# A change to a kernel

A Trainium2 kernel in Tile. Each change is traced through the code before it is run; then its result is given, and at the end why.

## The inputs

From the reference program:

~~~python
kernel_name = 'mk_pixart_seq_d1_seqx_r2_67aa4b'
~~~

The reference program's inputs, by name, type and shape:

~~~text
x: float32 [16, 1024, 512]
ctx_1024: float32 [16, 64, 512]
cond_1024: float32 [16, 512]
L0_xcond_Wq: float32 [512, 512]
L0_xcond_bq: float32 [512]
L0_xcond_Wkv: float32 [512, 1024]
L0_xcond_bkv: float32 [1024]
L0_xcond_Wp: float32 [512, 512]
L0_xcond_bp: float32 [512]
L0_xcond_Wss_q: float32 [512, 1024]
L0_xcond_bss_q: float32 [1024]
L0_xcond_Wss_kv: float32 [512, 1024]
L0_xcond_bss_kv: float32 [1024]
~~~

## The kernel

This version passes the check below.

~~~python
import math
from contextlib import ExitStack
import concourse.bass as bass
import concourse.tile as tile
from concourse import mybir
from concourse._compat import with_exitstack
from concourse.masks import make_identity
F32 = mybir.dt.float32
AF = mybir.ActivationFunctionType
ALU = mybir.AluOpType
AX = mybir.AxisListType
PSUM = bass.MemoryType.PSUM
P = 128
EPS = 1e-5
@with_exitstack
def cross_attention_block(
    ctx: ExitStack,
    tc: tile.TileContext,
    x: bass.AP,
    context: bass.AP,
    cond: bass.AP,
    w_q: bass.AP,
    b_q: bass.AP,
    w_kv: bass.AP,
    b_kv: bass.AP,
    w_p: bass.AP,
    b_p: bass.AP,
    w_ss_q: bass.AP,
    b_ss_q: bass.AP,
    w_ss_kv: bass.AP,
    b_ss_kv: bass.AP,
    out: bass.AP,
):
    nc = tc.nc
    B, LQ, H = x.shape
    LKV = context.shape[1]
    NH = 16
    DH = H // NH
    NC = H // P
    HPC = P // DH
    TB = 512
    NT = TB // P
    BPB = LQ // TB
    NB = B * BPB
    NJ = TB // 32
    SCALE = 1.0 / math.sqrt(DH)
    assert H == 512 and 2 * LKV == P and BPB == 2 and NC == 4 and HPC == 4 and B == 16
    const = ctx.enter_context(tc.tile_pool(name="const", bufs=1))
    xpool = ctx.enter_context(tc.tile_pool(name="xpool", bufs=6))
    hpool = ctx.enter_context(tc.tile_pool(name="hpool", bufs=2))
    qpool = ctx.enter_context(tc.tile_pool(name="qpool", bufs=1))
    big = ctx.enter_context(tc.tile_pool(name="big", bufs=4))
    rpool = ctx.enter_context(tc.tile_pool(name="rpool", bufs=2))
    opool = ctx.enter_context(tc.tile_pool(name="opool", bufs=3))
    obpool = ctx.enter_context(tc.tile_pool(name="obpool", bufs=3))
    kvpool = ctx.enter_context(tc.tile_pool(name="kvpool", bufs=1))
    small = ctx.enter_context(tc.tile_pool(name="small", bufs=3))
    ps_s = ctx.enter_context(tc.tile_pool(name="ps_s", bufs=2, space=PSUM))
    ps_m = ctx.enter_context(tc.tile_pool(name="ps_m", bufs=4, space=PSUM))
    ctx.enter_context(tc.manual_schedule())
    def bank(name):
        return ps_m.tile([P, TB], F32, tag="mm", name=name)
    c_sb = const.tile([B, H], F32, name="c_sb")
    nc.sync.dma_start(c_sb, cond)
    NBR = 6 * NC
    brow = const.tile([NBR, P], F32, name="brow")
    at = 0
    for src, n in ((b_ss_q, 2 * NC), (b_ss_kv, 2 * NC), (b_q, NC), (b_kv[0:H], NC)):
        nc.sync.dma_start(brow[at : at + n, :], src.rearrange("(r f) -> r f", f=P))
        at += n
    ctx_tiles, x_tiles = {}, {}
    def load_context(b):
        t = kvpool.tile([P, H], F32, tag="ctx", name=f"ctx_{b}", bufs=2)
        nc.sync.dma_start(t, context[b : b + 2].rearrange("b k h -> (b k) h"))
        ctx_tiles[b] = t
    def load_x(i):
        b, s = divmod(i, BPB)
        t = xpool.tile([P, NT, H], F32, tag="x", name=f"x_{i}")
        nc.sync.dma_start(t, x[b, s * TB : (s + 1) * TB, :].rearrange("(t p) h -> p t h", p=P))
        x_tiles[i] = t
    load_context(0)
    w_ss = {}
    for name, w, eng in (("kv", w_ss_kv, nc.scalar), ("q", w_ss_q, nc.sync)):
        for j in range(2):
            t = big.tile([P, NC, H], F32, tag="big", name=f"wss_{name}_{j}")
            eng.dma_start(t, w[:, j * H : (j + 1) * H].rearrange("(c p) o -> p c o", p=P))
            w_ss[name, j] = t
    load_x(0)
    w_kv_sb = const.tile([P, NC, 2 * H], F32, name="w_kv_sb")
    nc.scalar.dma_start(w_kv_sb, w_kv.rearrange("(c p) o -> p c o", p=P))
    w_q_sb = const.tile([P, NC, H], F32, name="w_q_sb")
    nc.sync.dma_start(w_q_sb, w_q.rearrange("(c p) o -> p c o", p=P))
    load_x(1)
    b_v_sb = const.tile([P, H], F32, name="b_v_sb")
    nc.scalar.dma_start(b_v_sb, b_kv[H : 2 * H].rearrange("(o h) -> o h", o=1).to_broadcast([P, H]))
    b_p_sb = const.tile([P, H], F32, name="b_p_sb")
    nc.scalar.dma_start(b_p_sb, b_p.rearrange("(o h) -> o h", o=1).to_broadcast([P, H]))
    w_p_sb = const.tile([P, NC, H], F32, name="w_p_sb")
    nc.scalar.dma_start(w_p_sb, w_p.rearrange("(c p) o -> p c o", p=P))
    for i in range(2, 5):
        load_x(i)
    ident = const.tile([P, P], F32, name="ident")
    make_identity(nc, ident)
    eps_sb = const.tile([P, 1], F32, name="eps_sb")
    nc.vector.memset(eps_sb, EPS)
    fold = const.tile([P, 2, 32], F32, name="fold")
    nc.vector.memset(fold, 0.0)
    for g in range(4):
        rows = slice(32 * g, 32 * g + 32)
        nc.vector.tensor_copy(fold[rows, g // 2, :], ident[rows, rows])
    pb = bank("pb")
    nc.tensor.transpose(pb[:, :NBR], brow, ident[:NBR, :NBR])
    bias_t = const.tile([P, NBR], F32, name="bias_t")
    nc.vector.tensor_copy(bias_t, pb[:, :NBR])
    bq_t = bias_t[:, 4 * NC : 5 * NC]
    bk_t = bias_t[:, 5 * NC : 6 * NC]
    silu = const.tile([B, H], F32, name="silu")
    nc.scalar.activation(silu, c_sb, AF.Exp, scale=-1.0)
    nc.vector.tensor_scalar_add(silu, silu, 1.0)
    nc.vector.reciprocal(silu, silu)
    nc.vector.tensor_mul(silu, silu, c_sb)
    pc = bank("pc")
    for c in range(NC):
        nc.tensor.transpose(
            pc[:, c * B : (c + 1) * B], silu[:, c * P : (c + 1) * P], ident[:B, :B]
        )
    silu_t = const.tile([P, NC, B], F32, name="silu_t")
    nc.vector.tensor_copy(silu_t.rearrange("p c b -> p (c b)"), pc[:, : NC * B])
    ss = {}
    def scale_shift(name, off):
        W = 2 * P
        pss = bank(f"pss_{name}")
        for c in range(NC):
            for p in range(4):
                nc.tensor.matmul(
                    pss[32 * p : 32 * p + B, :W],
                    lhsT=silu_t[:, c, :],
                    rhs=w_ss[name, p // 2][:, c, (p % 2) * W : (p % 2 + 1) * W],
                    start=(c == 0),
                    stop=(c == NC - 1),
                )
        rows = const.tile([P, W], F32, name=f"ssr_{name}")
        nc.vector.memset(rows, 0.0)
        for p in range(4):
            nc.vector.tensor_copy(rows[32 * p : 32 * p + B, :], pss[32 * p : 32 * p + B, :W])
        pst = bank(f"pst_{name}")
        for s in range(2):
            nc.tensor.transpose(pst[:, s * P : (s + 1) * P], rows[:, s * P : (s + 1) * P], ident)
        t = const.tile([P, 2 * NC, B], F32, name=f"ss_{name}")
        nc.vector.tensor_tensor(
            t.rearrange("f (p s) b -> f s p b", s=2),
            pst[:, : 2 * P].rearrange("f (s p b) -> f s p b", s=2, p=4)[:, :, :, :B],
            bias_t[:, off : off + 2 * NC]
            .rearrange("f (p s) -> f s p", s=2)
            .unsqueeze(3)
            .to_broadcast([P, 2, 4, B]),
            ALU.add,
        )
        nc.vector.tensor_scalar_add(t[:, :NC, :], t[:, :NC, :], 1.0)
        ss[name] = t
    def stats_rows(rows, mv, at):
        for j, r in enumerate(rows):
            bs = small.tile([P, 6], F32, tag="bs", name="bs")
            nc.vector.bn_stats(bs, r)
            nc.vector.bn_aggr(mv[:, at + j, :], bs)
    def rstd_of(mv, n, tag):
        rstd = small.tile([P, 2, n], F32, tag=f"rstd{tag}", name=f"rstd{tag}")
        nc.scalar.activation(rstd[:, 0, :], mv[:, :, 1], AF.Sqrt, bias=eps_sb)
        nc.vector.reciprocal(rstd[:, 0, :], rstd[:, 0, :])
        nc.vector.scalar_tensor_tensor(
            rstd[:, 1, :], mv[:, :, 0], -1.0, rstd[:, 0, :], ALU.mult, ALU.mult
        )
        return rstd
    q_mv, q_rstd, kv_rstd = {}, {}, {}
    def q_stats(i):
        b, s = divmod(i, BPB)
        if s == 0:
            q_mv[b] = small.tile([P, BPB * NT, 2], F32, tag="mvq", name=f"mvq_{b}")
        stats_rows([x_tiles[i][:, t, :] for t in range(NT)], q_mv[b], s * NT)
        if s == BPB - 1:
            q_rstd[b] = rstd_of(q_mv.pop(b), BPB * NT, "q")
    def kv_stats(b):
        mv = small.tile([P, 1, 2], F32, tag="mvk", name=f"mvk_{b}")
        stats_rows([ctx_tiles[b]], mv, 0)
        kv_rstd[b] = rstd_of(mv, 1, "k")
    def normalise(dst, src, rstd, j):
        nc.scalar.activation(
            dst, src, AF.Identity, bias=rstd[:, 1, j : j + 1], scale=rstd[:, 0, j : j + 1]
        )
    h_tiles = {}
    def hidden(i):
        b, s = divmod(i, BPB)
        h = hpool.tile([P, NT, H], F32, tag="h", name=f"h_{i}")
        for t in range(NT):
            normalise(h[:, t, :], x_tiles[i][:, t, :], q_rstd[b], s * NT + t)
            nc.gpsimd.tensor_add(x_tiles[i][:, t, :], x_tiles[i][:, t, :], b_p_sb)
        h_tiles[i] = h
    k_tiles, v_tiles, xk_tiles = {}, {}, {}
    def context_features(b):
        hk = kvpool.tile([P, H], F32, tag="hk", name=f"hk_{b}")
        normalise(hk, ctx_tiles.pop(b), kv_rstd.pop(b), 0)
        pt = bank(f"pkt_{b}")
        for c in range(NC):
            nc.tensor.transpose(pt[:, c * P : (c + 1) * P], hk[:, c * P : (c + 1) * P], ident)
        xk = kvpool.tile([P, NC, P], F32, tag="xk", name=f"xk_{b}")
        sk = ss["kv"]
        for c in range(NC):
            for j in range(2):
                at = c * P + j * LKV
                nc.scalar.activation(
                    xk[:, c, j * LKV : (j + 1) * LKV],
                    pt[:, at : at + LKV],
                    AF.Identity,
                    scale=sk[:, c, b + j : b + j + 1],
                    bias=sk[:, NC + c, b + j : b + j + 1],
                )
        xk_tiles[b] = xk
    def keys(b):
        xk = xk_tiles[b]
        pk = bank(f"pk_{b}")
        for o in range(NC):
            for c in range(NC):
                nc.tensor.matmul(
                    pk[:, o * P : (o + 1) * P],
                    lhsT=w_kv_sb[:, c, o * P : (o + 1) * P],
                    rhs=xk[:, c, :],
                    start=(c == 0),
                    stop=(c == NC - 1),
                )
        kt = kvpool.tile([P, NC, P], F32, tag="kt", name=f"kt_{b}", bufs=2)
        nc.vector.tensor_tensor(
            kt,
            pk.rearrange("p (c k) -> p c k", c=NC),
            bk_t.unsqueeze(2).to_broadcast([P, NC, P]),
            ALU.add,
        )
        for j in range(2):
            k_tiles[b + j] = kt[:, :, j * LKV : (j + 1) * LKV]
    def values(b):
        xk = xk_tiles.pop(b)
        pv = bank(f"pv_{b}")
        for c in range(NC):
            nc.tensor.matmul(
                pv,
                lhsT=xk[:, c, :],
                rhs=w_kv_sb[:, c, H : 2 * H],
                start=(c == 0),
                stop=(c == NC - 1),
            )
        for j in range(2):
            vt = kvpool.tile([P, 2, P], F32, tag="vt", name=f"vt_{b + j}", bufs=4)
            src = slice(j * LKV, (j + 1) * LKV)
            for n in range(2):
                nc.vector.tensor_tensor(
                    vt[n * LKV : (n + 1) * LKV],
                    pv[src].rearrange("p (u n f) -> p n u f", u=2, n=2)[:, n],
                    b_v_sb[src].rearrange("p (u n f) -> p n u f", u=2, n=2)[:, n],
                    ALU.add,
                )
            v_tiles[b + j] = vt
    xt_tiles, qt_tiles = {}, {}
    def features(i):
        b = i // BPB
        h = h_tiles.pop(i)
        sq = ss["q"]
        xt = qpool.tile([P, NC, TB], F32, tag="xt", name=f"xt_{i}")
        for c in range(NC):
            pt = bank(f"pxt_{i}_{c}")
            for t in range(NT):
                nc.tensor.transpose(
                    pt[:, t * P : (t + 1) * P], h[:, t, c * P : (c + 1) * P], ident
                )
            nc.scalar.activation(
                xt[:, c, :],
                pt,
                AF.Identity,
                bias=sq[:, NC + c, b : b + 1],
                scale=sq[:, c, b : b + 1],
            )
        xt_tiles[i] = xt
    def queries(i, o):
        xt = xt_tiles[i]
        if o == 0:
            qt_tiles[i] = qpool.tile([P, NC, TB], F32, tag="qt", name=f"qt_{i}")
        pq = bank(f"pq_{i}_{o}")
        for c in range(NC):
            nc.tensor.matmul(
                pq,
                lhsT=w_q_sb[:, c, o * P : (o + 1) * P],
                rhs=xt[:, c, :],
                start=(c == 0),
                stop=(c == NC - 1),
            )
        nc.scalar.activation(qt_tiles[i][:, o, :], pq, AF.Identity, bias=bq_t[:, o : o + 1])
    halves = {}
    def scores(i, u):
        kt, qt = k_tiles[i // BPB], qt_tiles[i]
        pss = []
        for e in range(2):
            pss.append(ps_s.tile([P, 2, TB], F32, tag="s", name=f"ps_{i}_{u}_{e}"))
        for n in range(2):
            for r in range(HPC):
                rows = slice(32 * r, 32 * r + 32)
                nc.tensor.matmul(
                    pss[r // 2][n * LKV : (n + 1) * LKV, r % 2, :],
                    lhsT=kt[rows, 2 * u + n, :],
                    rhs=qt[rows, 2 * u + n, :],
                    start=True,
                    stop=True,
                )
        m = small.tile([P, HPC, NJ], F32, tag="m", name=f"m_{i}_{u}")
        s_sb = big.tile([P, HPC, TB], F32, tag="big", name=f"s_{i}_{u}")
        for e in range(2):
            nc.vector.tensor_reduce(
                m[:, 2 * e : 2 * e + 2, :],
                pss[e].rearrange("p r (j a) -> p r j a", a=32),
                AX.X,
                ALU.max,
                apply_transpose=True,
            )
        for e in (1, 0):
            nc.scalar.copy(s_sb[:, 2 * e : 2 * e + 2, :], pss[e])
        halves[i, u] = {"m": m, "p": s_sb}
    def shift(i, u):
        d = halves[i, u]
        m, s_sb = d.pop("m"), d["p"]
        other = small.tile([P, HPC, NJ], F32, tag="mo", name=f"mo_{i}_{u}")
        for g in range(4):
            nc.scalar.copy(
                other[32 * (g ^ 1) : 32 * (g ^ 1) + 32], m[32 * g : 32 * g + 32]
            )
        nc.vector.tensor_max(m, m, other)
        mb = big.tile([P, HPC, TB], F32, tag="big", name=f"mb_{i}_{u}")
        nc.vector.transpose(
            mb.rearrange("p r q -> p (r q)"),
            m.rearrange("p r j -> p (r j)").unsqueeze(2).to_broadcast([P, HPC * NJ, 32]),
        )
        nc.gpsimd.tensor_tensor(s_sb, s_sb, mb, ALU.subtract)
    def weights(i, u):
        p = halves[i, u]["p"]
        nc.scalar.activation(p, p, AF.Exp, scale=SCALE)
    def sums(i, u):
        d = halves[i, u]
        l = small.tile([P, HPC, NJ], F32, tag="l", name=f"l_{i}_{u}")
        nc.vector.tensor_reduce(
            l,
            d["p"].rearrange("p r (j a) -> p r j a", a=32),
            AX.X,
            ALU.add,
            apply_transpose=True,
        )
        d["l"] = l
    def inverses(i, u):
        d = halves[i, u]
        l = d.pop("l")
        pl = bank(f"pl_{i}_{u}")
        for n in range(2):
            for r in range(HPC):
                nc.tensor.matmul(
                    pl[32 * r : 32 * r + 32, n * NJ : (n + 1) * NJ],
                    lhsT=fold[:, n, :],
                    rhs=l[:, r, :],
                    start=True,
                    stop=True,
                )
        v = small.tile([P, 2 * NJ], F32, tag="v", name=f"v_{i}_{u}")
        nc.vector.reciprocal(v, pl[:, : 2 * NJ])
        vb = rpool.tile([P, 2, TB], F32, tag="vb", name=f"vb_{i}_{u}")
        nc.vector.transpose(
            vb.rearrange("p n q -> p (n q)"),
            v.unsqueeze(2).to_broadcast([P, 2 * NJ, 32]),
        )
        d["vb"] = vb
    ot_tiles = {}
    def mix(i, u):
        d = halves.pop((i, u))
        p, vb, vt = d["p"], d["vb"], v_tiles[i // BPB]
        po = [bank(f"po_{i}_{u}_{n}") for n in range(2)]
        for r in range(HPC):
            for n in range(2):
                rows = slice(n * LKV, (n + 1) * LKV)
                nc.tensor.matmul(
                    po[n][32 * r : 32 * r + 32, :],
                    lhsT=vt[rows, u, 32 * r : 32 * r + 32],
                    rhs=p[rows, r, :],
                    start=True,
                    stop=True,
                )
        ot = opool.tile([P, 2, TB], F32, tag="ot", name=f"ot_{i}_{u}")
        for n in range(2):
            nc.vector.tensor_mul(ot[:, n, :], po[n], vb[:, n, :])
        ot_tiles[i, u] = ot
    def project(i, t):
        b, s = divmod(i, BPB)
        pp = bank(f"pp_{i}_{t}")
        for c in range(NC):
            nc.tensor.matmul(
                pp,
                lhsT=ot_tiles[i, c // 2][:, c % 2, t * P : (t + 1) * P],
                rhs=w_p_sb[:, c, :],
                start=(c == 0),
                stop=(c == NC - 1),
            )
        ob = obpool.tile([P, H], F32, tag="ob", name=f"ob_{i}_{t}")
        nc.vector.tensor_add(ob, pp, x_tiles[i][:, t, :])
        at_row = s * TB + t * P
        nc.sync.dma_start(out[b, at_row : at_row + P, :], ob)
        if t == NT - 1:
            x_tiles.pop(i)
    scale_shift("kv", 2 * NC)
    kv_stats(0)
    context_features(0)
    scale_shift("q", 0)
    q_stats(0)
    q_stats(1)
    hidden(0)
    features(0)
    keys(0)
    values(0)
    for i in range(NB + 1):
        now, last, nxt = i < NB, i > 0, i + 1 < NB
        if now:
            if i % 4 == 0 and i // 2 + 2 < B:
                load_context(i // 2 + 2)
            queries(i, 0)
        if last:
            sums(i - 1, 1)
            inverses(i - 1, 1)
        if nxt:
            hidden(i + 1)
        if now:
            queries(i, 1)
            scores(i, 0)
        if last:
            mix(i - 1, 1)
        if now:
            shift(i, 0)
            queries(i, 2)
            if i % 2 == 0 and i + 3 < NB:
                q_stats(i + 2)
                q_stats(i + 3)
            queries(i, 3)
            weights(i, 0)
            scores(i, 1)
        if last:
            project(i - 1, 0)
        if now:
            sums(i, 0)
            shift(i, 1)
        if last:
            project(i - 1, 1)
        if nxt:
            features(i + 1)
        if now:
            inverses(i, 0)
            weights(i, 1)
        if last:
            project(i - 1, 2)
        if now and i % 4 == 2 and i // 2 + 1 < B:
            kv_stats(i // 2 + 1)
            context_features(i // 2 + 1)
        if now and i % 4 == 3 and i // 2 + 1 < B:
            keys(i // 2 + 1)
            values(i // 2 + 1)
        if last:
            project(i - 1, 3)
        if now:
            mix(i, 0)
            if i + 5 < NB:
                load_x(i + 5)
_INS = [
    "x",
    "ctx_1024",
    "cond_1024",
    "L0_xcond_Wq",
    "L0_xcond_bq",
    "L0_xcond_Wkv",
    "L0_xcond_bkv",
    "L0_xcond_Wp",
    "L0_xcond_bp",
    "L0_xcond_Wss_q",
    "L0_xcond_bss_q",
    "L0_xcond_Wss_kv",
    "L0_xcond_bss_kv",
]
_OUTS = [((16, 1024, 512), "float32")]
def kernel(**inputs):
    import numpy as _np
    import concourse.bacc as _bacc
    import concourse.tile as _tile
    from concourse import mybir as _mybir
    from concourse.bass_utils import run_bass_kernel_spmd as _run
    nc = _bacc.Bacc("TRN2", target_bir_lowering=False, num_devices=1)
    arrays, args = {}, []
    for name in _INS:
        a = _np.ascontiguousarray(inputs[name])
        arrays[f"in_{name}_dram"] = a
        args.append(nc.dram_tensor(f"in_{name}_dram", a.shape, _mybir.dt.from_np(a.dtype), kind="ExternalInput").ap())
    for i, (shape, dtype) in enumerate(_OUTS):
        dt = _mybir.dt.from_np(_np.dtype(dtype))
        args.append(nc.dram_tensor(f"out_{i}_dram", shape, dt, kind="ExternalOutput").ap())
    with _tile.TileContext(nc) as tc:
        cross_attention_block(tc, *args)
    r = _run(nc, [arrays], core_ids=[0])
    return r.results[0]["out_0_dram"]
~~~

## The check

Each version is built for the chip and then run in the instruction-level simulator with its race detector on. The run must end, and the outputs must be finite and agree with the reference within bounds. A version can fail by a data race, a semaphore race, a deadlock, NaN or inf, wrong values, a read of memory that it has not written, or a refusal by the build. The simulator fills memory that was never written with NaN and refuses most reads of bytes that still belong to an earlier tile. Tile gives a tile its slot at its first write; tiles of one tag take their slots in the order in which the code first writes them, while other ready work may be reordered; a deadlock over slots is found when the kernel is built.

## Change 1, to the kernel above

~~~diff
--- before.py
+++ after.py
@@ -6,6 +6,7 @@
 from concourse._compat import with_exitstack
 from concourse.masks import make_identity
 F32 = mybir.dt.float32
+I32 = mybir.dt.int32
 AF = mybir.ActivationFunctionType
 ALU = mybir.AluOpType
 AX = mybir.AxisListType
@@ -42,16 +43,18 @@
     NT = TB // P
     BPB = LQ // TB
     NB = B * BPB
-    NJ = TB // 32
+    UQ = TB // 2
+    NJ = UQ // 32
+    HK = LKV // 2
     SCALE = 1.0 / math.sqrt(DH)
     assert H == 512 and 2 * LKV == P and BPB == 2 and NC == 4 and HPC == 4 and B == 16
     const = ctx.enter_context(tc.tile_pool(name="const", bufs=1))
     xpool = ctx.enter_context(tc.tile_pool(name="xpool", bufs=6))
-    hpool = ctx.enter_context(tc.tile_pool(name="hpool", bufs=2))
-    qpool = ctx.enter_context(tc.tile_pool(name="qpool", bufs=1))
-    big = ctx.enter_context(tc.tile_pool(name="big", bufs=4))
+    hpool = ctx.enter_context(tc.tile_pool(name="hpool", bufs=1))
+    qpool = ctx.enter_context(tc.tile_pool(name="qpool", bufs=2))
+    big = ctx.enter_context(tc.tile_pool(name="big", bufs=3))
     rpool = ctx.enter_context(tc.tile_pool(name="rpool", bufs=2))
-    opool = ctx.enter_context(tc.tile_pool(name="opool", bufs=3))
+    opool = ctx.enter_context(tc.tile_pool(name="opool", bufs=2))
     obpool = ctx.enter_context(tc.tile_pool(name="obpool", bufs=3))
     kvpool = ctx.enter_context(tc.tile_pool(name="kvpool", bufs=1))
     small = ctx.enter_context(tc.tile_pool(name="small", bufs=3))
@@ -70,7 +73,7 @@
         at += n
     ctx_tiles, x_tiles = {}, {}
     def load_context(b):
-        t = kvpool.tile([P, H], F32, tag="ctx", name=f"ctx_{b}", bufs=2)
+        t = kvpool.tile([P, H], F32, tag="ctx", name=f"ctx_{b}")
         nc.sync.dma_start(t, context[b : b + 2].rearrange("b k h -> (b k) h"))
         ctx_tiles[b] = t
     def load_x(i):
@@ -82,7 +85,8 @@
     w_ss = {}
     for name, w, eng in (("kv", w_ss_kv, nc.scalar), ("q", w_ss_q, nc.sync)):
         for j in range(2):
-            t = big.tile([P, NC, H], F32, tag="big", name=f"wss_{name}_{j}")
+            pool, tag = (big, "big") if name == "kv" else (xpool, "x")
+            t = pool.tile([P, NC, H], F32, tag=tag, name=f"wss_{name}_{j}")
             eng.dma_start(t, w[:, j * H : (j + 1) * H].rearrange("(c p) o -> p c o", p=P))
             w_ss[name, j] = t
     load_x(0)
@@ -91,23 +95,20 @@
     w_q_sb = const.tile([P, NC, H], F32, name="w_q_sb")
     nc.sync.dma_start(w_q_sb, w_q.rearrange("(c p) o -> p c o", p=P))
     load_x(1)
-    b_v_sb = const.tile([P, H], F32, name="b_v_sb")
-    nc.scalar.dma_start(b_v_sb, b_kv[H : 2 * H].rearrange("(o h) -> o h", o=1).to_broadcast([P, H]))
+    b_v_sb = const.tile([P, P], F32, name="b_v_sb")
+    for c in range(NC):
+        nc.scalar.dma_start(
+            b_v_sb[c * 32 : (c + 1) * 32, :],
+            b_kv[H + c * P : H + (c + 1) * P].rearrange("(o h) -> o h", o=1).to_broadcast([32, P]),
+        )
     b_p_sb = const.tile([P, H], F32, name="b_p_sb")
     nc.scalar.dma_start(b_p_sb, b_p.rearrange("(o h) -> o h", o=1).to_broadcast([P, H]))
     w_p_sb = const.tile([P, NC, H], F32, name="w_p_sb")
     nc.scalar.dma_start(w_p_sb, w_p.rearrange("(c p) o -> p c o", p=P))
-    for i in range(2, 5):
+    for i in range(2, 4):
         load_x(i)
     ident = const.tile([P, P], F32, name="ident")
     make_identity(nc, ident)
-    eps_sb = const.tile([P, 1], F32, name="eps_sb")
-    nc.vector.memset(eps_sb, EPS)
-    fold = const.tile([P, 2, 32], F32, name="fold")
-    nc.vector.memset(fold, 0.0)
-    for g in range(4):
-        rows = slice(32 * g, 32 * g + 32)
-        nc.vector.tensor_copy(fold[rows, g // 2, :], ident[rows, rows])
     pb = bank("pb")
     nc.tensor.transpose(pb[:, :NBR], brow, ident[:NBR, :NBR])
     bias_t = const.tile([P, NBR], F32, name="bias_t")
@@ -158,47 +159,60 @@
         )
         nc.vector.tensor_scalar_add(t[:, :NC, :], t[:, :NC, :], 1.0)
         ss[name] = t
-    def stats_rows(rows, mv, at):
+    def stats_rows(rows, tag):
+        mv = small.tile([P, len(rows), 2], F32, tag=f"mv{tag}", name=f"mv{tag}")
         for j, r in enumerate(rows):
             bs = small.tile([P, 6], F32, tag="bs", name="bs")
             nc.vector.bn_stats(bs, r)
-            nc.vector.bn_aggr(mv[:, at + j, :], bs)
+            nc.vector.bn_aggr(mv[:, j, :], bs)
+        return mv
     def rstd_of(mv, n, tag):
         rstd = small.tile([P, 2, n], F32, tag=f"rstd{tag}", name=f"rstd{tag}")
-        nc.scalar.activation(rstd[:, 0, :], mv[:, :, 1], AF.Sqrt, bias=eps_sb)
-        nc.vector.reciprocal(rstd[:, 0, :], rstd[:, 0, :])
+        tmp = small.tile([P, 2, n], F32, tag=f"newton{tag}", name=f"newton{tag}")
+        y, v, t = rstd[:, 0, :], tmp[:, 0, :], tmp[:, 1, :]
+        nc.vector.tensor_scalar_add(v, mv[:, :, 1], EPS)
+        nc.vector.tensor_single_scalar(
+            y.bitcast(I32), v.bitcast(I32), 1, op=ALU.arith_shift_right
+        )
+        nc.vector.tensor_scalar(
+            y.bitcast(I32), y.bitcast(I32), -1, 0x5F3759DF, ALU.mult, ALU.add
+        )
+        for _ in range(3):
+            nc.vector.scalar_tensor_tensor(t, y, -0.5, y, ALU.mult, ALU.mult)
+            nc.vector.tensor_mul(t, t, v)
+            nc.vector.scalar_tensor_tensor(y, t, 1.5, y, ALU.add, ALU.mult)
         nc.vector.scalar_tensor_tensor(
-            rstd[:, 1, :], mv[:, :, 0], -1.0, rstd[:, 0, :], ALU.mult, ALU.mult
+            rstd[:, 1, :], mv[:, :, 0], -1.0, y, ALU.mult, ALU.mult
         )
         return rstd
     q_mv, q_rstd, kv_rstd = {}, {}, {}
     def q_stats(i):
-        b, s = divmod(i, BPB)
-        if s == 0:
-            q_mv[b] = small.tile([P, BPB * NT, 2], F32, tag="mvq", name=f"mvq_{b}")
-        stats_rows([x_tiles[i][:, t, :] for t in range(NT)], q_mv[b], s * NT)
-        if s == BPB - 1:
-            q_rstd[b] = rstd_of(q_mv.pop(b), BPB * NT, "q")
+        q_mv[i] = stats_rows([x_tiles[i][:, t, :] for t in range(NT)], "q")
+    def q_scale(i):
+        q_rstd[i] = rstd_of(q_mv.pop(i), NT, "q")
     def kv_stats(b):
-        mv = small.tile([P, 1, 2], F32, tag="mvk", name=f"mvk_{b}")
-        stats_rows([ctx_tiles[b]], mv, 0)
-        kv_rstd[b] = rstd_of(mv, 1, "k")
+        kv_rstd[b] = rstd_of(stats_rows([ctx_tiles[b]], "k"), 1, "k")
     def normalise(dst, src, rstd, j):
         nc.scalar.activation(
             dst, src, AF.Identity, bias=rstd[:, 1, j : j + 1], scale=rstd[:, 0, j : j + 1]
         )
     h_tiles = {}
     def hidden(i):
-        b, s = divmod(i, BPB)
         h = hpool.tile([P, NT, H], F32, tag="h", name=f"h_{i}")
+        rstd = q_rstd.pop(i)
         for t in range(NT):
-            normalise(h[:, t, :], x_tiles[i][:, t, :], q_rstd[b], s * NT + t)
+            normalise(h[:, t, :], x_tiles[i][:, t, :], rstd, t)
+        h_tiles[i] = h
+    def residual(i):
+        for t in range(NT):
             nc.gpsimd.tensor_add(x_tiles[i][:, t, :], x_tiles[i][:, t, :], b_p_sb)
-        h_tiles[i] = h
-    k_tiles, v_tiles, xk_tiles = {}, {}, {}
-    def context_features(b):
+    k_tiles, v_tiles, xk_tiles, hk_tiles = {}, {}, {}, {}
+    def context_hidden(b):
         hk = kvpool.tile([P, H], F32, tag="hk", name=f"hk_{b}")
         normalise(hk, ctx_tiles.pop(b), kv_rstd.pop(b), 0)
+        hk_tiles[b] = hk
+    def context_features(b):
+        hk = hk_tiles.pop(b)
         pt = bank(f"pkt_{b}")
         for c in range(NC):
             nc.tensor.transpose(pt[:, c * P : (c + 1) * P], hk[:, c * P : (c + 1) * P], ident)
@@ -238,32 +252,31 @@
             k_tiles[b + j] = kt[:, :, j * LKV : (j + 1) * LKV]
     def values(b):
         xk = xk_tiles.pop(b)
-        pv = bank(f"pv_{b}")
-        for c in range(NC):
-            nc.tensor.matmul(
-                pv,
-                lhsT=xk[:, c, :],
-                rhs=w_kv_sb[:, c, H : 2 * H],
-                start=(c == 0),
-                stop=(c == NC - 1),
-            )
+        pv = bank(f"pv_{b}").rearrange("p (j z f) -> p j z f", j=2, z=2)
+        for j in range(2):
+            for z in range(2):
+                at = j * LKV + z * HK
+                for k in range(NC):
+                    for c in range(NC):
+                        nc.tensor.matmul(
+                            pv[c * 32 : (c + 1) * 32, j, z, :],
+                            lhsT=xk[:, k, at : at + HK],
+                            rhs=w_kv_sb[:, k, H + c * P : H + (c + 1) * P],
+                            start=(k == 0),
+                            stop=(k == NC - 1),
+                        )
         for j in range(2):
             vt = kvpool.tile([P, 2, P], F32, tag="vt", name=f"vt_{b + j}", bufs=4)
-            src = slice(j * LKV, (j + 1) * LKV)
-            for n in range(2):
-                nc.vector.tensor_tensor(
-                    vt[n * LKV : (n + 1) * LKV],
-                    pv[src].rearrange("p (u n f) -> p n u f", u=2, n=2)[:, n],
-                    b_v_sb[src].rearrange("p (u n f) -> p n u f", u=2, n=2)[:, n],
-                    ALU.add,
-                )
+            nc.vector.tensor_tensor(
+                vt, pv[:, j], b_v_sb.unsqueeze(1).to_broadcast([P, 2, P]), ALU.add
+            )
             v_tiles[b + j] = vt
     xt_tiles, qt_tiles = {}, {}
     def features(i):
         b = i // BPB
         h = h_tiles.pop(i)
         sq = ss["q"]
-        xt = qpool.tile([P, NC, TB], F32, tag="xt", name=f"xt_{i}")
+        xt = qpool.tile([P, NC, TB], F32, tag="xt", name=f"xt_{i}", bufs=1)
         for c in range(NC):
             pt = bank(f"pxt_{i}_{c}")
             for t in range(NT):
@@ -292,111 +305,98 @@
                 stop=(c == NC - 1),
             )
         nc.scalar.activation(qt_tiles[i][:, o, :], pq, AF.Identity, bias=bq_t[:, o : o + 1])
-    halves = {}
+    units = {}
     def scores(i, u):
         kt, qt = k_tiles[i // BPB], qt_tiles[i]
         pss = []
         for e in range(2):
-            pss.append(ps_s.tile([P, 2, TB], F32, tag="s", name=f"ps_{i}_{u}_{e}"))
-        for n in range(2):
+            t = ps_s.tile([P, 2, TB], F32, tag="s", name=f"ps_{i}_{u}_{e}")
+            pss.append(t.rearrange("p r (z q) -> p r z q", z=2))
+        for z in range(2):
             for r in range(HPC):
                 rows = slice(32 * r, 32 * r + 32)
-                nc.tensor.matmul(
-                    pss[r // 2][n * LKV : (n + 1) * LKV, r % 2, :],
-                    lhsT=kt[rows, 2 * u + n, :],
-                    rhs=qt[rows, 2 * u + n, :],
-                    start=True,
-                    stop=True,
-                )
-        m = small.tile([P, HPC, NJ], F32, tag="m", name=f"m_{i}_{u}")
-        s_sb = big.tile([P, HPC, TB], F32, tag="big", name=f"s_{i}_{u}")
+                for c in range(NC):
+                    nc.tensor.matmul(
+                        pss[r // 2][32 * c : 32 * c + 32, r % 2, z, :],
+                        lhsT=kt[rows, c, z * HK : (z + 1) * HK],
+                        rhs=qt[rows, c, u * UQ : (u + 1) * UQ],
+                        start=True,
+                        stop=True,
+                    )
+        m2 = small.tile([P, HPC, 2, NJ], F32, tag="m2", name=f"m2_{i}_{u}")
+        s_sb = big.tile([P, HPC, 2, UQ], F32, tag="big", name=f"s_{i}_{u}")
         for e in range(2):
+            rs = slice(2 * e, 2 * e + 2)
             nc.vector.tensor_reduce(
-                m[:, 2 * e : 2 * e + 2, :],
-                pss[e].rearrange("p r (j a) -> p r j a", a=32),
+                m2[:, rs].rearrange("p r z j -> p r (z j)"),
+                pss[e].rearrange("p r z (j a) -> p r (z j) a", a=32),
                 AX.X,
                 ALU.max,
                 apply_transpose=True,
             )
-        for e in (1, 0):
-            nc.scalar.copy(s_sb[:, 2 * e : 2 * e + 2, :], pss[e])
-        halves[i, u] = {"m": m, "p": s_sb}
-    def shift(i, u):
-        d = halves[i, u]
-        m, s_sb = d.pop("m"), d["p"]
-        other = small.tile([P, HPC, NJ], F32, tag="mo", name=f"mo_{i}_{u}")
-        for g in range(4):
-            nc.scalar.copy(
-                other[32 * (g ^ 1) : 32 * (g ^ 1) + 32], m[32 * g : 32 * g + 32]
-            )
-        nc.vector.tensor_max(m, m, other)
-        mb = big.tile([P, HPC, TB], F32, tag="big", name=f"mb_{i}_{u}")
+            nc.scalar.copy(s_sb[:, rs], pss[e])
+        m = small.tile([P, HPC, NJ], F32, tag="m", name=f"m_{i}_{u}")
+        nc.vector.tensor_max(m, m2[:, :, 0, :], m2[:, :, 1, :])
+        mb = rpool.tile([P, HPC, UQ], F32, tag="mb", name=f"mb_{i}_{u}")
         nc.vector.transpose(
             mb.rearrange("p r q -> p (r q)"),
             m.rearrange("p r j -> p (r j)").unsqueeze(2).to_broadcast([P, HPC * NJ, 32]),
         )
-        nc.gpsimd.tensor_tensor(s_sb, s_sb, mb, ALU.subtract)
+        nc.gpsimd.tensor_tensor(
+            s_sb, s_sb, mb.unsqueeze(2).to_broadcast([P, HPC, 2, UQ]), ALU.subtract
+        )
+        units[i, u] = s_sb
     def weights(i, u):
-        p = halves[i, u]["p"]
+        p = units[i, u]
         nc.scalar.activation(p, p, AF.Exp, scale=SCALE)
-    def sums(i, u):
-        d = halves[i, u]
-        l = small.tile([P, HPC, NJ], F32, tag="l", name=f"l_{i}_{u}")
+    def divide(i, u):
+        p = units[i, u]
+        l2 = small.tile([P, HPC, 2, NJ], F32, tag="l2", name=f"l2_{i}_{u}")
         nc.vector.tensor_reduce(
-            l,
-            d["p"].rearrange("p r (j a) -> p r j a", a=32),
+            l2.rearrange("p r z j -> p r (z j)"),
+            p.rearrange("p r z (j a) -> p r (z j) a", a=32),
             AX.X,
             ALU.add,
             apply_transpose=True,
         )
-        d["l"] = l
-    def inverses(i, u):
-        d = halves[i, u]
-        l = d.pop("l")
-        pl = bank(f"pl_{i}_{u}")
-        for n in range(2):
-            for r in range(HPC):
-                nc.tensor.matmul(
-                    pl[32 * r : 32 * r + 32, n * NJ : (n + 1) * NJ],
-                    lhsT=fold[:, n, :],
-                    rhs=l[:, r, :],
-                    start=True,
-                    stop=True,
-                )
-        v = small.tile([P, 2 * NJ], F32, tag="v", name=f"v_{i}_{u}")
-        nc.vector.reciprocal(v, pl[:, : 2 * NJ])
-        vb = rpool.tile([P, 2, TB], F32, tag="vb", name=f"vb_{i}_{u}")
+        v = small.tile([P, HPC, NJ], F32, tag="v", name=f"v_{i}_{u}")
+        nc.vector.tensor_add(v, l2[:, :, 0, :], l2[:, :, 1, :])
+        nc.vector.reciprocal(v, v)
+        vb = rpool.tile([P, HPC, UQ], F32, tag="vb", name=f"vb_{i}_{u}")
         nc.vector.transpose(
-            vb.rearrange("p n q -> p (n q)"),
-            v.unsqueeze(2).to_broadcast([P, 2 * NJ, 32]),
-        )
-        d["vb"] = vb
+            vb.rearrange("p r q -> p (r q)"),
+            v.rearrange("p r j -> p (r j)").unsqueeze(2).to_broadcast([P, HPC * NJ, 32]),
+        )
+        nc.gpsimd.tensor_tensor(
+            p, p, vb.unsqueeze(2).to_broadcast([P, HPC, 2, UQ]), ALU.mult
+        )
     ot_tiles = {}
     def mix(i, u):
-        d = halves.pop((i, u))
-        p, vb, vt = d["p"], d["vb"], v_tiles[i // BPB]
-        po = [bank(f"po_{i}_{u}_{n}") for n in range(2)]
-        for r in range(HPC):
-            for n in range(2):
-                rows = slice(n * LKV, (n + 1) * LKV)
-                nc.tensor.matmul(
-                    po[n][32 * r : 32 * r + 32, :],
-                    lhsT=vt[rows, u, 32 * r : 32 * r + 32],
-                    rhs=p[rows, r, :],
-                    start=True,
-                    stop=True,
-                )
-        ot = opool.tile([P, 2, TB], F32, tag="ot", name=f"ot_{i}_{u}")
-        for n in range(2):
-            nc.vector.tensor_mul(ot[:, n, :], po[n], vb[:, n, :])
+        p, vt = units.pop((i, u)), v_tiles[i // BPB]
+        po = [ps_s.tile([P, 2, TB], F32, tag="s", name=f"po_{i}_{u}_{e}") for e in range(2)]
+        for z in range(2):
+            for c in range(NC):
+                rows = slice(32 * c, 32 * c + 32)
+                for r in range(HPC):
+                    nc.tensor.matmul(
+                        po[c // 2][32 * r : 32 * r + 32, c % 2, :UQ],
+                        lhsT=vt[rows, z, 32 * r : 32 * r + 32],
+                        rhs=p[rows, r, z, :],
+                        start=(z == 0),
+                        stop=(z == 1),
+                    )
+        ot = opool.tile([P, NC, UQ], F32, tag="ot", name=f"ot_{i}_{u}")
+        for e in range(2):
+            nc.scalar.copy(ot[:, 2 * e : 2 * e + 2, :], po[e][:, :, :UQ])
         ot_tiles[i, u] = ot
     def project(i, t):
         b, s = divmod(i, BPB)
+        u, w = divmod(t, 2)
         pp = bank(f"pp_{i}_{t}")
         for c in range(NC):
             nc.tensor.matmul(
                 pp,
-                lhsT=ot_tiles[i, c // 2][:, c % 2, t * P : (t + 1) * P],
+                lhsT=ot_tiles[i, u][:, c, w * P : (w + 1) * P],
                 rhs=w_p_sb[:, c, :],
                 start=(c == 0),
                 stop=(c == NC - 1),
@@ -409,65 +409,85 @@
             x_tiles.pop(i)
     scale_shift("kv", 2 * NC)
     kv_stats(0)
+    context_hidden(0)
     context_features(0)
     scale_shift("q", 0)
+    load_x(4)
+    load_x(5)
     q_stats(0)
+    q_scale(0)
+    hidden(0)
+    residual(0)
+    features(0)
     q_stats(1)
-    hidden(0)
-    features(0)
+    q_scale(1)
+    hidden(1)
+    residual(1)
     keys(0)
+    for o in range(NC):
+        queries(0, o)
+    features(1)
     values(0)
+    q_stats(2)
+    q_scale(2)
     for i in range(NB + 1):
-        now, last, nxt = i < NB, i > 0, i + 1 < NB
-        if now:
-            if i % 4 == 0 and i // 2 + 2 < B:
-                load_context(i // 2 + 2)
-            queries(i, 0)
-        if last:
-            sums(i - 1, 1)
-            inverses(i - 1, 1)
+        now, last, nxt, nxt2 = i < NB, i > 0, i + 1 < NB, i + 2 < NB
+        kvb = i // 4 * 2 + 2
+        kv = i % 4 if kvb < B else None
+        if now:
+            scores(i, 0)
         if nxt:
-            hidden(i + 1)
-        if now:
-            queries(i, 1)
-            scores(i, 0)
+            queries(i + 1, 0)
+        if i + 3 < NB:
+            q_stats(i + 3)
+        if nxt:
+            queries(i + 1, 1)
         if last:
             mix(i - 1, 1)
         if now:
-            shift(i, 0)
-            queries(i, 2)
-            if i % 2 == 0 and i + 3 < NB:
-                q_stats(i + 2)
-                q_stats(i + 3)
-            queries(i, 3)
             weights(i, 0)
+        if nxt2:
+            hidden(i + 2)
+        if kv == 0:
+            load_context(kvb)
+        if kv == 1:
+            context_hidden(kvb)
+        if kv == 2:
+            context_features(kvb)
+        if now:
+            divide(i, 0)
+        if last:
+            project(i - 1, 1)
+            project(i - 1, 2)
+        if kv == 3:
+            keys(kvb)
+        if now:
             scores(i, 1)
         if last:
-            project(i - 1, 0)
-        if now:
-            sums(i, 0)
-            shift(i, 1)
-        if last:
-            project(i - 1, 1)
+            project(i - 1, 3)
+        if nxt2:
+            residual(i + 2)
+        if last and i + 5 < NB:
+            load_x(i + 5)
+        if i + 3 < NB:
+            q_scale(i + 3)
+        if kv == 0:
+            kv_stats(kvb)
         if nxt:
-            features(i + 1)
-        if now:
-            inverses(i, 0)
+            queries(i + 1, 2)
+        if now:
             weights(i, 1)
-        if last:
-            project(i - 1, 2)
-        if now and i % 4 == 2 and i // 2 + 1 < B:
-            kv_stats(i // 2 + 1)
-            context_features(i // 2 + 1)
-        if now and i % 4 == 3 and i // 2 + 1 < B:
-            keys(i // 2 + 1)
-            values(i // 2 + 1)
-        if last:
-            project(i - 1, 3)
+        if nxt:
+            queries(i + 1, 3)
         if now:
             mix(i, 0)
-            if i + 5 < NB:
-                load_x(i + 5)
+            divide(i, 1)
+        if nxt2:
+            features(i + 2)
+        if now:
+            project(i, 0)
+        if kv == 3:
+            values(kvb)
 _INS = [
     "x",
     "ctx_1024",
~~~

### Trace

1. Hunks.
- `I32` added; `UQ`=256, `NJ`=8, `HK`=32.
- Pools: `hpool` 1, `qpool` 2, `big` 3, `opool` 2; `ctx` one slot.
- `wss_q` tiles move to tag "x" in `xpool`.
- `b_v_sb` becomes [128,128], four broadcast DMAs; early `load_x` covers 0..3; `eps_sb`, `fold` removed.
- `rstd_of`: integer seed plus three Newton steps on VectorE; stats per block.
- `residual`, `context_hidden` split out.
- `values`: 64 matmuls into quadrants of one bank; `xt` one slot.
- `scores`, `divide`, `mix` rebuilt; `po` moves to `ps_s`; `mb` to `rpool`.
- `project` reads `ot` by token half; prologue and loop reordered.

2. SBUF per partition. Does it fit? const: `w_kv_sb` 16384, `w_q_sb` and `w_p_sb` 8192 each, `c_sb`, `silu`, `b_p_sb` 2048 each, `brow`, `ident`, `b_v_sb` 512 each, `bias_t` 96, `silu_t` 256, `ssr` 2×1024, `ss` 2×512: 43872. `xpool` 6×8192=49152; `hpool` 8192; `qpool` 8192+16384=24576; `big` 24576; `rpool` two tags ×2×4096=16384; `opool` 8192; `obpool` 6144; `kvpool` 2048×3+4096+4096=14336; `small` 3×(24+32+32+32+8+8+8+256+128+256+128)=2736. Sum 198160 bytes plus padding, about 194 KiB. The old kernel by the same count: 45.7K const, 49152, 16384, 16384, 32768, 8192, 12288, 6144, 16384, about 2.5K, near 206000 bytes. The new one is smaller. PSUM stays 2×2+4=8 banks.

3. Tag "x", six slots. First writes: `wss_q_0`, `wss_q_1`, x0..x3 fill them. x4, x5 are loaded after `scale_shift("q", 0)`, the last reader of both weight tiles, so two slots free. On trip i=1, `load_x(6)` needs x0 free; `project(0,3)` precedes it on the same trip, and `project(0,0)` ran on trip 0. Trip 26 loads x31. `q_stats(i + 3)` on trip 3 reads x6, loaded on trip 1. Every load follows the release it needs.

4. Single-slot tags. `h`: `hidden(1)` follows `features(0)`; on trip i `hidden(i+2)` follows `features(i+1)` of trip i−1. `xt`: `features(i+2)` follows `queries(i+1, 3)`. `ctx`: `load_context(2)` on trip 0 follows the prologue's `context_hidden(0)`; `load_context(4)` on trip 4 follows `context_hidden(2)` on trip 1. `xk`: `context_features(4)` on trip 6 follows `values(2)` on trip 3. `qt`, two slots: `queries(i+1, 0)` needs qt(i−1), last read by `scores(i-1, 1)` a trip earlier. No writer stands ahead of the reader it replaces.

5. `big`, `ot`, `ps_s`. At `scores(i,0)` only s(i−1,1) is live; at `scores(i,1)` only s(i,0). `ot`: `mix(i-1,1)` coexists with ot(i−1,0), and ot(i−2,1) ended at `project(i-2,3)`. `mix(i,0)` follows `project(i-1,1)` and `project(i-1,3)`. In `ps_s` each pair is read inside the function that writes it, before the next pair. Does `ot` feed the right rows? t=0,1 take u=0, w=0,1, written by `mix(i,0)`; t=2,3 take `mix(i-1,1)`, earlier on that trip. Trip 32 finishes block 31.

6. Keys and values in time. Trip 3: `keys(2)` goes to the second `kt` slot while `scores(3,1)` reads `k_tiles[1]`; trip 4 reads `k_tiles[2]`. `values(2)` writes vt2, vt3; `mix(3,1)` on trip 4 still reads vt1, four slots. Trip 27 builds batch 14; from trip 28 `kvb`=16 gives `kv` None. All dictionary entries exist before use.

7. PSUM row tiles. The Trainium skill, "PSUM — Partial Sum Buffer", warns that different row tiles may not write one bank at once. `scores`: row tile is 32r, the bank is `pss[r // 2][.., r % 2]`, 512 floats each, so four row tiles take four banks; c selects the quadrant. `mix`: row tile 32c writes `po[c // 2][.., c % 2]`, again its own bank. `values` contracts over all 128 rows. Across functions a slot is reused only after its readers finish. No bank is shared between row tiles.

8. Written-bits. In `mix` each bank × quadrant (c, r) holds one group, started at z=0, closed at z=1; other starts clear other quadrants. In `values` quadrant c runs k=0..3 for (j,z) before the next (j,z) starts; a start clears bits, not data. In `scores` every matmul is its own group. `po[e][:, :, :UQ]` reads only the 256 written columns; `pv` is written in 4×128 columns on all quadrants.

9. Arithmetic of attention. Score partition 32c+k is key z·32+k of head (c,r). The transposed reduce works in 32×32 blocks, so `m2` holds the maximum over that quadrant's 32 keys; `tensor_max` joins z, covering 64 keys, and the transpose returns it to key partitions. `l2` and `v` match. `vt[32c+k, z, 32r+d]` is value feature c·128+32r+d, biased by `b_v_sb` row block c. `ot[32r+d, c, q]` matches `w_p_sb[:, c, :]`. `residual(i+2)` changes x after `q_stats` (trip i−1) and `hidden(i+2)`, once per block: 0, 1 in the prologue, 2..31 in the loop.

10. The seed. `tensor_single_scalar(..., 1, op=ALU.arith_shift_right)` halves the bits of v. Then `-1, 0x5F3759DF, ALU.mult, ALU.add` on int32. The Trainium skill, "VectorE: DVE Perf Modes", states that integer operands are converted to fp32, exact only below 2^24. For v=1.0 the bits 0x3F800000 shift to 0x1FC00000, and the result is 0x3F7759DF, below 2^31; fp32 spacing near 1.6e9 is 128, a relative change of 128/2^23, about 1.5e-5 in the seed. Each step gives y·(1.5 − 0.5·v·y²); an error of 3.4% falls to 1.7e-3, 5e-6, then rounding. v ≥ 1e-5 keeps it finite. `y` is written through `y.bitcast(I32)` before its float read, and `t` before `tensor_mul`. Is an arithmetic right shift a legal int32 operation? The Trainium skill, "DVE: scalar operands, raw-bit mode, write accounting and state across instructions", lists it among the ALU's shifts. The builder's lines for `tensor_single_scalar` are not printed.

11. Other new operands. Both GpSimd operations read SBUF only, the first after VectorE and ScalarE writes that Tile orders. `pv[:, j]` is the single PSUM input of its add. All two-input VectorE operations start at partition 0. No activation used `eps_sb` apart from the removed Sqrt, and `fold` went with `inverses`.

12. Weighing. Space shrinks, slot orders close, banks and groups are disjoint, and the layout reproduces the softmax. The riskiest new access is the row-tiled accumulation in `mix`, closed by `po[c // 2][32 * r : 32 * r + 32, c % 2, :UQ]`. The least checked place is the integer seed in `rstd_of`, where a refusal by the build would come first. The forecast is a pass.

Verdict before the run: it passes the check (chance of passing: 70 in 100).

### Result

The version passed the check. It also gave the right result on a Trainium2 chip.

## Why change 1 passed

A near version failed with a data race:

~~~text
PsumBankConflict: PSUM bank conflict (core 0): PE WRITE(po_0_0_0_697) and the earlier PE WRITE(po_0_0_0_697) both use PSUM bank 7, partitions 0-31, and nothing orders them: the earlier instruction is PE instruction #254 and engine PE is only synchronized with PE instructions through #213. PSUM collision: two Tensor Engine matmuls from different row tiles (stationary operands at SBUF partitions 0 and 32, tiling mode 32x32) write the same PSUM bank quadrant (partitions 0-31 and 0-31) without ordering. The PE array runs different row tiles of one tiling mode concurrently; on trn2 this is NRT error 1004 (PSUM_COLLISION) at 4 or more fp32 columns per matmul and silently wrong sums at 1-2 columns. [cut]
~~~

From that version to this one:

~~~diff
--- before.py
+++ after.py
@@ -374,5 +374,5 @@
     def mix(i, u):
         p, vt = units.pop((i, u)), v_tiles[i // BPB]
-        po = [bank(f"po_{i}_{u}_{e}").rearrange("p (c q) -> p c q", c=2) for e in range(2)]
+        po = [ps_s.tile([P, 2, TB], F32, tag="s", name=f"po_{i}_{u}_{e}") for e in range(2)]
         for z in range(2):
             for c in range(NC):
@@ -380,5 +380,5 @@
                 for r in range(HPC):
                     nc.tensor.matmul(
-                        po[c // 2][32 * r : 32 * r + 32, c % 2, :],
+                        po[c // 2][32 * r : 32 * r + 32, c % 2, :UQ],
                         lhsT=vt[rows, z, 32 * r : 32 * r + 32],
                         rhs=p[rows, r, z, :],
@@ -388,5 +388,5 @@
         ot = opool.tile([P, NC, UQ], F32, tag="ot", name=f"ot_{i}_{u}")
         for e in range(2):
-            nc.scalar.copy(ot[:, 2 * e : 2 * e + 2, :], po[e])
+            nc.scalar.copy(ot[:, 2 * e : 2 * e + 2, :], po[e][:, :, :UQ])
         ot_tiles[i, u] = ot
     def project(i, t):
~~~

The riskiest place is `mix`. Its stationary operand `vt[rows, z, ...]` starts at partition 32c, so each c is a separate row tile. The rule comes from the Trainium skill, "PSUM — Partial Sum Buffer": different row tiles may not write one bank at the same time. The message states the same rule.

In the near version, `bank(...)` was one 2 KiB bank split into two halves of 256 columns. There c=0 and c=1 (stationary partitions 0 and 32) both wrote `po_0_0_0` on partitions 0-31 at r=0, the pair the message names. At 256 columns, above the message's threshold of 4, this means error 1004.

`ps_s.tile([P, 2, TB], ...)` spans two banks, and `po[c // 2][32 * r : 32 * r + 32, c % 2, :UQ]` steps 512 floats per c, so four row tiles use four banks. The original kernel was protected likewise by `po[n]`, one bank per row tile.

The same line keeps the z=0/z=1 groups apart. With a shared bank, the start for c=1 would clear the written-bits of c=0, and z=1 would likely overwrite instead of add (not run).

The trace in hindsight. The forecast was right. Steps 7 and 8 decided it, and step 12 named the `mix` output slice that the near version lacked.

Step 2 has one false figure. The old `small` pool is not "about 2.5K" but 3×1064 = 3192 bytes, which makes the old total 206556. The new total of 198160 recounts correctly, so the finding stands.

Step 10 rested on the unprinted builder lines for `tensor_single_scalar`. The build accepted the int32 shift and seed, and the chip run gave the right result, which settles that doubt for these inputs.

To carry over. When a change gives matmuls stationary operands at different 32-partition offsets, map each row tile to its PSUM bank in bytes. Two 256-column outputs of different row tiles of one tiling mode, packed into one 2 KiB bank on the same quadrant with nothing to order them, collide even though their columns are disjoint.
